# A change to a kernel

A Trainium2 kernel in raw Bass. Each change is traced through the code before it is run; then its result is given, and at the end why.

## The inputs

From the reference program:

~~~python
kernel_name = 'mk_seq_postln_d2_jaxref_r4_a4c859'
~~~

The reference program's inputs, by name, type and shape:

~~~text
L0_attn_x: float32 [2, 2048, 256]
L0_attn_q_w: float32 [256, 256]
L0_attn_k_w: float32 [256, 256]
L0_attn_v_w: float32 [256, 256]
L0_attn_o_w: float32 [256, 256]
L0_ffn_w_freq_real: float32 [256, 256]
L0_ffn_w_freq_imag: float32 [256, 256]
L0_ffn_bias: float32 [256]
L1_attn_w_qkv: float32 [256, 1536]
L1_attn_b_qkv: float32 [1536]
L1_attn_w_fc: float32 [512, 256]
L1_attn_b_fc: float32 [256]
L1_attn_gamma: float32 [256]
L1_attn_beta: float32 [256]
L1_ffn_centroids: float32 [8, 256]
L1_ffn_ln_g: float32 [8, 256]
L1_ffn_ln_b: float32 [8, 256]
L1_ffn_w1: float32 [8, 256, 1024]
L1_ffn_b1: float32 [8, 1024]
L1_ffn_w2: float32 [8, 1024, 256]
L1_ffn_b2: float32 [8, 256]
~~~

## The kernel

This version passes the check below. Parts that the changes do not touch are left out, as marked.

~~~python
from contextlib import ExitStack
import functools
import numpy as np
import concourse.bass as bass
from concourse import mybir
F32 = mybir.dt.float32
BF16 = mybir.dt.bfloat16
I32 = mybir.dt.int32
ALU = mybir.AluOpType
ACTF = mybir.ActivationFunctionType
X = mybir.AxisListType.X
P = 128
BATCHES, LENGTH, D = 2, 2048, 256
TOKENS = BATCHES * LENGTH
KC = D // P
BLOCKS = TOKENS // P
TILE = 512
BPT = TILE // P
TILES = TOKENS // TILE
HEADS, HD = 16, 16
GH = 4
GROUPS = HEADS // GH
BPB = LENGTH // P
QT = LENGTH // TILE
EXTRA = 32
TERMS = [(0, 0), (0, 1), (0, 2), (1, 0), (1, 1), (2, 0)]
MAX_ROWS = (1, 3, 5)
H1, DX = 8, 64
PAIRS = H1 * DX // P
EXPERTS, FF = 8, 1024
FC = FF // P
SLOT_TILES = BLOCKS + EXPERTS - 1
ROW = D + 2
MASKED = -1e30
GRAM_STEP = 2
FOLD_LAG = 3
FOLD_PULL, ROUTE_PULL = 1, 2
TURN_LAG = 6
PULL_A, PULL_B = 3, 1.7
NO_TOKEN = 1 << 20
REGION = TOKENS + P
SMALL = 8 + 32 + 64 + 40 + 40 + 8
ROWS_AHEAD, W1_AHEAD = 6, 3
class Signal:
    def __init__(self, nc, ctx, name, step=1):
        self.sem, self.step, self.n = ctx.enter_context(nc.semaphore(name)), step, 0
    def done(self, ins):
        ins.then_inc(self.sem, self.step)
        self.n += self.step
        return (self, self.n)
class Waits:
    def __init__(self):
        self.seen = {}
    def __call__(self, engine, *marks):
        need = {}
        for signal, n in [m for m in marks if m is not None]:
            need[signal] = max(n, need.get(signal, 0))
        for signal, n in need.items():
            if self.seen.get((id(engine), signal), 0) < n:
                engine.wait_ge(signal.sem, n)
                self.seen[(id(engine), signal)] = n
def program(nc, t, out):
    ctx = ExitStack()
    with ctx:
        pe, act, dve, pool, sp = nc.tensor, nc.scalar, nc.vector, nc.gpsimd, nc.sync
        wait = Waits()
        def signal(name, step=1):
            return Signal(nc, ctx, name, step)
        def sb(name, shape, dt=F32):
            return ctx.enter_context(nc.sbuf_tensor(name, shape, dt))
        by_pe, by_act, by_dve, by_pool = (signal(n) for n in ("by_pe", "by_act", "by_dve", "by_pool"))
        OPS = 2 * GH * LENGTH * 2
        PRING = 2 * GH
        VBYTES = BLOCKS * HEADS * (HD + 1) * 4
        big = sb("big", [P, (3 * OPS + PRING * 4096 + VBYTES) // 4])
        def carve(at, shape, dt=F32, parts=P):
            size = 2 if dt == BF16 else 4
            n = int(np.prod(shape))
            assert at % 4 == 0 and at + n * size <= 3 * OPS + PRING * 4096 + VBYTES
            v = big[0:parts, at // 4:(at + n * size) // 4]
            if dt != F32:
                v = v.bitcast(dt)
            if len(shape) > 1:
                names = " ".join(f"a{i}" for i in range(len(shape)))
                v = v.rearrange(f"p ({names}) -> p {names}", **{f"a{i}": s for i, s in enumerate(shape)})
            return v
        AT_P, AT_V = 3 * OPS, 3 * OPS + PRING * 4096
# ... lines 88 to 109 left out
        pair = [ctx.enter_context(nc.psum_tensor(f"pair{i}", [P, 2 * TILE], F32)) for i in range(2)]
        single = [ctx.enter_context(nc.psum_tensor(f"single{i}", [P, TILE], F32)) for i in range(4)]
        bank = [pair[0][:, 0:TILE], pair[0][:, TILE:], pair[1][:, 0:TILE], pair[1][:, TILE:]] + \
               [s[:, :] for s in single]
        split_dram = nc.dram_tensor("split_dram", [2, 3, D, TOKENS], BF16).ap()
        routed_dram = nc.dram_tensor("routed_dram", [EXPERTS * REGION + P, ROW], F32).ap()
        def load(dst, src, name, engine=sp):
            s = signal(name, 16)
            return s.done(engine.dma_start(dst, src))
        x_view = t["L0_attn_x"].rearrange("b (n p) d -> p (b n) d", p=P)
# ... lines 120 to 122 left out
        AT_A = 2 * OPS
# ... lines 124 to 128 left out
        AT_SPEC = OPS
# ... lines 130 to 153 left out
        PROJECT_BANKS = (2, 3, 7)
# ... lines 155 to 205 left out
        def project_tile(tile):
# ... lines 207 to 210 left out
            for side, scale in ((0, 1.0 / np.sqrt(HD)), (1, 1.0)):
                for m in range(KC):
# ... lines 213 to 228 left out
                    middle = by_act.done(act.activation(parts[s][:, 1, :], rest[s][:, :], ACTF.Copy))
                    wait(pool, middle)
                    low = by_pool.done(pool.tensor_tensor(parts[s][:, 2, :], rest[s][:, :], parts[s][:, 1, :],
                                                          ALU.subtract))
                    wait(sp, low)
                    part_free[s] = store_sig[s].done(sp.dma_start(
                        split_dram[side, :, m * P:(m + 1) * P, cols].rearrange("a p n -> p a n"), parts[s][:, :, :]))
# ... lines 236 to 258 left out
        def load_operands(u):
            b, g = units[u]
            s = u % 3
            chunk = g * GH * HD // P
            first_tile = b * LENGTH // TILE
            wait(sp, *[stored[side, chunk, first_tile + i] for side in range(2) for i in range(LENGTH // TILE)])
            if u < 3:
                if s == 1:
                    wait(sp, spectral_ready)
                if s == 2:
                    wait(sp, projected_at[TILES - 1], *part_free, v_ready[TILES - 1], part_last, padded)
                sp_src = t["c_key_rows"].bitcast(BF16)
                for h in range(GH):
                    op_sig[s].done(sp.dma_start(k_op[s][0:EXTRA, h, :], sp_src))
            else:
                wait(sp, op_free[s])
            op_sig[s].done(sp.dma_start(q_op[s][0:EXTRA, :, :, :], t["c_query_rows"].bitcast(BF16)[:, g, :, :, :]))
            for i, (q_part, k_part) in enumerate(TERMS):
                rows = slice(EXTRA + i * HD, EXTRA + (i + 1) * HD)
                q_src, k_src = (split_dram[side, part, g * GH * HD:(g + 1) * GH * HD, b * LENGTH:(b + 1) * LENGTH]
                                .rearrange("(h r) n -> r h n", h=GH) for side, part in ((0, q_part), (1, k_part)))
                op_sig[s].done(sp.dma_start(k_op[s][rows, :, :], k_src))
                for qt in range(QT):
                    op_ready[u] = op_sig[s].done(sp.dma_start(q_op[s][rows, qt, :, :],
                                                              q_src[:, :, qt * TILE:(qt + 1) * TILE]))
        ring_free = [None] * 3
        ring_at = 0
        def ring():
            nonlocal ring_at
            i = ring_at % 3
            ring_at += 1
            wait(pe, ring_free[i])
            return 4 + i, i
# ... lines 292 to 298 left out
        def max_chunks(u):
# ... lines 300 to 302 left out
            for qt in range(QT):
                pm = part_max[n_max % 2]
                reduced = None
                for r in range(BPT):
                    qb = qt * BPT + r
                    left = (r + 1) * P
                    per = max(1, TILE // left)
                    pieces = [([h], c, TILE) for h in range(GH) for c in range(qt)]
                    pieces += [(list(range(h, h + per)), qt, left) for h in range(0, GH, per)] if per in (1, 2, 4) \
                        else [([h], qt, left) for h in range(GH)]
                    for heads, c, width in pieces:
                        b, i = ring()
                        wait(pe, op_ready[u], masks_in, identb_in)
                        for n, h in enumerate(heads):
                            mm = pe.matmul(bank[b][:, n * width:(n + 1) * width],
                                           q_op[s][:, qt, h, r * P:(r + 1) * P],
                                           k_op[s][:, h, c * TILE:c * TILE + width], start=True, stop=True)
                            if c == qt:
                                mm = pe.matmul(bank[b][:, (n + 1) * width - P:(n + 1) * width], ident_b[:, :],
# ... lines 322 to 324 left out
                        reduced = ring_free[i] = by_dve.done(dve.tensor_reduce(
                            pm[:, r, heads[0]:heads[0] + len(heads), c],
                            bank[b][:, 0:len(heads) * width].rearrange("p (h n) -> p h n", n=width), X, ALU.max))
                        for n in [n for n, (at, _) in enumerate(later) if at <= ring_at][::-1]:
                            later.pop(n)[1]()
                        yield
# ... lines 331 to 336 left out
                wait(dve, negated)
                wait(pool, negated, parts_read[m])
                high = by_pool.done(pool.tensor_copy(mp[:, 0, :], neg_max[:, :]))
                wait(pool, high)
                rested = by_pool.done(pool.tensor_tensor(max_rest[:, :], neg_max[:, :], mp[:, 0, :], ALU.subtract))
                wait(pool, rested)
                middle = by_pool.done(pool.tensor_copy(mp[:, 1, :], max_rest[:, :]))
                wait(pool, middle)
                low = last_low = by_pool.done(pool.tensor_tensor(mp[:, 2, :], max_rest[:, :], mp[:, 1, :],
                                                                 ALU.subtract))
                later.append((ring_at + TURN_LAG, functools.partial(send_maxima, u, qt, m, low)))
        def send_maxima(u, qt, m, low):
# ... lines 349 to 355 left out
            copied = ring_free[i] = by_dve.done(dve.tensor_copy(max_t[m][:, :], bank[b].bitcast(BF16)[0:n, 0:P]))
            wait(sp, copied)
            for a, row in enumerate(MAX_ROWS):
                dst = q_op[u % 3][row:row + 1, qt, :, :].rearrange("o h n -> o (h n)")
                sent = max_sig[m].done(sp.dma_start(dst, max_t[m][a * GH * BPT:(a + 1) * GH * BPT, :]))
            max_rows_in[u, qt] = max_t_free[m] = sent
        pair_free = [None, None]
# ... lines 363 to 367 left out
        last_normalized = None
        normalized = {}
        def pairs_of(qt):
            out = [[(2 * i, 0, 0), (2 * i + 1, 0, TILE)] for i in range(2 * qt)]
            k = qt * BPT
            return out + [[(k, 0, 0), (k + 1, P, TILE)], [(k + 2, 2 * P, 2 * P), (k + 3, 3 * P, TILE)]]
        def pull(source, n):
            for _ in range(n):
                if next(source, StopIteration) is StopIteration:
                    return
        def products(job):
            nonlocal sums_free
            u, qt, pieces, tiles, exps, first, last = job
            b, g = units[u]
            if first:
                wait(pe, sums_free)
            for n, (kb, q0, at) in enumerate(pieces):
                wait(pe, *exps)
                for h in range(GH):
                    mm = pe.matmul(sums[32 * h:32 * h + HD + 1, q0:TILE], v_aug[:, b * BPB + kb, g * GH + h, :],
                                   p_ring[tiles[h]][:, at:at + TILE - q0], start=(first and n == 0),
                                   stop=(last and n == 1), skip_group_check=True)
                done = by_pe.done(mm)
                if n == 1:
                    for i in tiles:
                        p_free[i] = done
                    if last:
                        finish_tile(u, qt, done)
                yield
        def finish_tile(u, qt, summed):
            nonlocal sums_free, n_acc
            b, g = units[u]
            a = n_acc % 2
            n_acc += 1
            wait(act, summed, acc_free[a])
            sums_free = copied = by_act.done(act.activation(acc_t[a][:, :], sums, ACTF.Copy))
            put_off.append([3, functools.partial(divide_tile, u, qt, a, copied)])
        def divide_tile(u, qt, a, copied):
# ... lines 406 to 417 left out
            dst = tok[:, blk:blk + BPT, g * GH * HD:(g + 1) * GH * HD].rearrange("p r (h n) -> p r h n", h=GH)
            normalized[u, qt] = last_normalized = ring_free[i] = by_dve.done(dve.tensor_tensor(
                dst, view[:, :, :, 0:HD], recip_l[:, :, :].unsqueeze(3).broadcast_to([P, BPT, GH, HD]), ALU.mult))
        def all_max_chunks():
            for u in range(len(units)):
                yield from max_chunks(u)
            while later:
                later.pop(0)[1]()
        def run_put_off(force=False):
            for entry in list(put_off):
                entry[0] -= 1
                if force or entry[0] <= 0:
                    put_off.remove(entry)
                    entry[1]()
        for tile in range(QT):
            for _ in project_tile(tile):
                pass
        load_operands(0)
        spectral_ready = fold_spectral()
        load_operands(1)
        ahead = all_max_chunks()
        for tile in range(QT, TILES):
            for _ in project_tile(tile):
                pull(ahead, PULL_A)
        wait(sp, pad_set)
        padded = load(routed_dram[EXPERTS * REGION:, :], pad_row, "padded")
        load_operands(2)
        wait(dve, bank_free[7])
        sums_free = by_dve.done(dve.memset(sums, 0.0))
        for i in range(PRING):
            p_free[i] = v_ready[TILES - 1]
        for b in range(4):
            wait(pe, bank_free[b])
        waiting, put_off = None, []
        owed = 0.0
        for u in range(len(units)):
            s = u % 3
            for qt in range(QT):
                while (u, qt) not in max_rows_in:
                    pull(ahead, 1)
                pairs = pairs_of(qt)
                for n_pairs, pieces in enumerate(pairs):
                    lo, hi = pieces[0][2], pieces[1][2] + TILE - pieces[1][1]
                    work = products(waiting) if waiting else iter(())
                    tiles, exps = [], []
                    for h in range(GH):
                        ps = n_pair % 2
                        n_pair += 1
                        wait(pe, pair_free[ps], max_rows_in[u, qt])
                        for kb, q0, at in pieces:
                            mm = pe.matmul(pair[ps][:, at:at + TILE - q0], k_op[s][:, h, kb * P:(kb + 1) * P],
                                           q_op[s][:, qt, h, q0:TILE], start=True, stop=True)
                            if kb >= qt * BPT:
                                mm = pe.matmul(pair[ps][:, at:at + P], ident_b[:, :], masks[:, 0, :],
                                               start=False, stop=True, skip_group_check=True)
                        scored = by_pe.done(mm)
                        pt = n_p % PRING
                        n_p += 1
                        wait(act, scored, p_free[pt])
                        pair_free[ps] = by_act.done(act.activation(p_ring[pt][:, lo:hi], pair[ps][:, lo:hi], ACTF.Exp))
                        tiles.append(pt)
                        exps.append(pair_free[ps])
                        owed += PULL_B
                        while owed >= 1:
                            if max_unit <= u + 1:
                                pull(ahead, 1)
                            owed -= 1
                        run_put_off()
                        if h % 2:
                            pull(work, 1)
                    pull(work, 10)
                    waiting = (u, qt, pieces, tiles, exps, n_pairs == 0, n_pairs == len(pairs) - 1)
            op_free[s] = scored
            if u + 3 < len(units):
                load_operands(u + 3)
        pull(products(waiting), 10)
        run_put_off(True)
        attention_done = normalized[len(units) - 1, QT - 1]
        by_pe_last = acc_free[(n_acc - 1) % 2]
        small = sb("small", [P, SMALL])
        spectral_bias = sb("spectral_bias", [P, D])
        fc_bias = sb("fc_bias", [1, D])
        columns = sb("columns", [P, 2 * EXPERTS * KC + EXPERTS * FC])
        cent_t = sb("cent_t", [P, KC, EXPERTS])
        tile_expert = sb("tile_expert", [1, 40], I32)
        position = sb("position", [P, BLOCKS], I32)
        tile_row = sb("tile_row", [1, 40], I32)
        pad_at = sb("pad_at", [1, EXPERTS], I32)
        scores1_stat = sb("scores1_stat", [P, 3, PAIRS])
        shift = sb("shift", [P, 2, BPT])
        W_BYTES = EXPERTS * KC * FF * 4
        w1 = carve(0, [EXPERTS, KC, FF])
        w2 = carve(W_BYTES, [EXPERTS, FC, D])
        AT_X = AT_P - W_BYTES // EXPERTS
        EARLY = (AT_X - W_BYTES) * EXPERTS // W_BYTES
        attn1 = carve(AT_X, [PAIRS, P])
        attn1_t = carve(AT_X + 2048, [PAIRS, P])
        bv_wide = carve(AT_X + 4096, [PAIRS, P])
        staged = carve(AT_X + 6144, [P])
        wqk = carve(AT_P, [KC, 2 * H1 * DX])
        wfc = carve(AT_P + 8192, [PAIRS, D])
        folded_fc = carve(AT_P + 12288, [PAIRS, D])
        wv = carve(AT_P + 16384, [KC, H1 * DX])
        gram_k_row = carve(AT_P + 20480, [H1 * DX], parts=1)
        gram_k = carve(AT_P + 22528, [KC, H1 * DX])
        gram = carve(AT_P + 26624, [KC, D + 1])
        turned_x = [carve(AT_V + i * 4096, [KC, TILE]) for i in range(2)]
        ow = carve(AT_V + 8192, [KC, D])
        gamma = carve(AT_V + 8192, [D])
        beta = carve(AT_V + 9216, [D])
        channel = [carve(AT_V + 10240 + b * 2048, [KC, D]) for b in range(BATCHES)]
        pad_tile = carve(AT_V + 10240, [ROW])
        res = [carve(AT_V + 14336 + i * 4096, [BPT, D]) for i in range(2)]
        wv_t = carve(AT_V + 22528, [PAIRS, D])
        bq = carve(AT_V + 26624, [H1 * DX], parts=1)
        bk_wide = carve(AT_V + 28672, [H1 * DX])
        b2_all = carve(AT_V + VBYTES - 8192, [EXPERTS, D])
        channel_bias = [acc_t[1][:, b * D:(b + 1) * D] for b in range(BATCHES)]
        scratch = acc_t[0]
        before = scratch[:, 344:344 + P]
        wait(sp, attention_done, by_pe_last)
        wait(act, attention_done, by_pe_last)
        ow_in = load(ow[:, :, :], t["L0_attn_o_w"].rearrange("(c p) n -> p c n", p=P), "ow_in", act)
        res_sig = [signal(f"res_in{i}", 16) for i in range(2)]
        res_in = {}
        def load_x(g):
            res_in[g] = res_sig[g % 2].done(sp.dma_start(res[g % 2][:, :, :], x_view[:, g * BPT:(g + 1) * BPT, :]))
        load_x(0)
        load_x(1)
        bias_in = load(spectral_bias[:, :], t["L0_ffn_bias"].unsqueeze(0).broadcast_to([P, D]), "bias_in", act)
        stage_in = signal("stage_in", 16)
        n_g, n_f = EXPERTS * KC, EXPERTS * FC
        rows = 0
        for src in (t["L1_ffn_ln_g"].rearrange("e (c p) -> (e c) p", p=P),
                    t["L1_ffn_ln_b"].rearrange("e (c p) -> (e c) p", p=P),
                    t["L1_ffn_b1"].rearrange("e (c p) -> (e c) p", p=P),
                    t["L1_ffn_centroids"].rearrange("e (c p) -> (e c) p", p=P),
                    t["L1_attn_b_qkv"][2 * H1 * DX:].rearrange("(a p) -> a p", p=P)):
            params_in = stage_in.done(act.dma_start(staged[rows:rows + src.shape[0], :], src))
            rows += src.shape[0]
        n_staged = rows
        ch_in = signal("channel_in", 16)
        w_qkv1 = t["L1_attn_w_qkv"].rearrange("(c p) n -> p c n", p=P)
        b_qkv1 = t["L1_attn_b_qkv"].unsqueeze(0)
        ch_in.done(act.dma_start(wv[:, :, :], w_qkv1[:, :, 2 * H1 * DX:]))
        ch_in.done(act.dma_start(wqk[:, :, :], w_qkv1[:, :, 0:2 * H1 * DX]))
        ch_in.done(act.dma_start(wfc[:, :, :], t["L1_attn_w_fc"].rearrange("(h e) n -> e h n", e=P)))
        ch_in.done(act.dma_start(bq, b_qkv1[:, 0:H1 * DX]))
        ch_in.done(act.dma_start(bk_wide, b_qkv1[:, H1 * DX:2 * H1 * DX].broadcast_to([P, H1 * DX])))
        ch_in.done(act.dma_start(fc_bias[:, :], t["L1_attn_b_fc"].unsqueeze(0)))
        ch_in.done(act.dma_start(before, t["c_before"]))
        channel_in = ch_in.done(act.dma_start(small[:, :], t["c_small"]))
        w_sig = signal("experts_in", 16)
        w2_view = t["L1_ffn_w2"].rearrange("e (c p) n -> p e c n", p=P)
        def load_experts(first):
            mark = None
            if first:
                for e in range(EXPERTS):
                    mark = w_sig.done(sp.dma_start(w1[:, e, :, :],
                                                   t["L1_ffn_w1"][e].rearrange("(c p) f -> p c f", p=P)))
            for e in range(EARLY) if first else range(EARLY, EXPERTS):
                mark = w_sig.done(sp.dma_start(w2[:, e, :, :], w2_view[:, e, :, :]))
            return mark
        TURN_BANKS, PRODUCT_BANKS, ROUTE_BANK, FOLD_BANKS = (0, 1), (2, 3, 4), 5, (6, 7)
# ... lines 582 to 585 left out
        def product_bank():
            nonlocal n_mult
            n_mult += 1
            return PRODUCT_BANKS[n_mult % len(PRODUCT_BANKS)]
        def turn(g, ready):
# ... lines 591 to 594 left out
            for c, b in enumerate(TURN_BANKS):
# ... lines 596 to 599 left out
                wait(act, turned, turn_free[slot])
                bank_free[b] = by_act.done(act.activation(turned_x[slot][:, c, :], bank[b], ACTF.Copy))
            return slot, bank_free[TURN_BANKS[1]]
        def multiply(turned, weight, *ready):
            slot, copied = turned
            banks = [product_bank() for _ in range(2)]
            wait(pe, copied, *ready)
            marks = []
            for half, b in enumerate(banks):
                wait(pe, bank_free[b])
                for j in range(2):
                    r = 2 * half + j
                    for c in range(KC):
                        mm = pe.matmul(bank[b][:, j * D:(j + 1) * D], turned_x[slot][:, c, r * P:(r + 1) * P],
                                       weight[:, c, :], start=(c == 0), stop=(c == KC - 1))
                marks.append(by_pe.done(mm))
            turn_free[slot] = marks[-1]
            return banks, marks
        def add_to(dst, banks, summed, addend, *ready):
            for half, b in enumerate(banks):
                wait(dve, summed[half], *ready)
                bank_free[b] = by_dve.done(dve.tensor_tensor(
                    dst[:, 2 * half:2 * half + 2, :], bank[b].rearrange("p (j n) -> p j n", j=2), addend(half), ALU.add))
            return bank_free[banks[1]]
# ... lines 624 to 637 left out
        def norm_end(begun, srcs, dsts, engine):
# ... lines 639 to 643 left out
            if engine is dve:
                for r in range(n):
                    mark = by_dve.done(dve.tensor_scalar(dsts[r], srcs[r], moments[:, m, r, 0:1], rstd[:, m, r:r + 1],
                                                         ALU.subtract, ALU.mult))
                return mark
            shifted = by_dve.done(dve.scalar_tensor_tensor(shift[:, m, 0:n], moments[:, m, 0:n, 0], -1.0,
                                                           rstd[:, m, 0:n], ALU.mult, ALU.mult))
            wait(act, shifted)
            for r in range(n):
                mark = by_act.done(act.activation(dsts[r], srcs[r], ACTF.Identity, bias=shift[:, m, r:r + 1],
# ... lines 654 to 656 left out
        def norm_later(rows, eps, ready, then):
            begun_norms.append((norm_begin(rows, eps, ready), rows, then))
        def end_norms(left):
            while len(begun_norms) > left:
                begun, rows, then = begun_norms.pop(0)
                then(norm_end(begun, rows, rows, act))
        def group_of(g):
            return tok[:, g * BPT:(g + 1) * BPT, 0:D]
        def blocks(g):
            return [tok[:, g * BPT + r, 0:D] for r in range(BPT)]
# ... lines 667 to 669 left out
        class OutputProjection:
            def __init__(self, g):
                self.g = g
            def turn(self):
                self.turned = turn(self.g, attention_done)
            def rest(self):
                g = self.g
                banks, summed = multiply(self.turned, ow, ow_in)
                added = add_to(group_of(g), banks, summed, lambda h: res[g % 2][:, 2 * h:2 * h + 2, :], res_in[g])
                if g + 2 < TILES:
                    wait(sp, added)
                    load_x(g + 2)
                res_free[g % 2] = added
                norm_later(blocks(g), 0, added, lambda mark: x1_done.update({g: mark}))
        class SpectralMap:
            def __init__(self, g):
                self.g = g
            def turn(self):
                if self.g not in x1_done:
                    end_norms(0)
                self.turned = turn(self.g, x1_done[self.g])
            def rest(self):
                g = self.g
                banks, summed = multiply(self.turned, spectral, spectral_ready)
                added = add_to(group_of(g), banks, summed,
                               lambda h: spectral_bias[:, :].unsqueeze(1).broadcast_to([P, 2, D]), bias_in, x1_done[g])
                norm_later(blocks(g), 0, added, lambda mark: (x2_done.update({g: mark}), x2_job.update({g: n_job})))
        class ChannelMap:
            def __init__(self, g):
                self.g, self.batch = g, g * TILE // LENGTH
            def turn(self):
                if self.g not in x2_done:
                    end_norms(0)
                if self.batch not in channel_ready:
                    pull(folds, 10 ** 6, lambda: self.batch in channel_ready)
                self.turned = turn(self.g, x2_done[self.g])
            def rest(self):
                g, y = self.g, res[self.g % 2]
                banks, summed = multiply(self.turned, channel[self.batch], channel_ready[self.batch])
                added = add_to(y, banks, summed,
                               lambda h: channel_bias[self.batch].unsqueeze(1).broadcast_to([P, 2, D]), res_free[g % 2])
                wait(pool, summed[1], gram_read[self.batch], norm_params_in)
                self.shifted = by_pool.done(pool.tensor_tensor(group_of(g), group_of(g), beta.unsqueeze(1)
                                                               .broadcast_to([P, BPT, D]), ALU.add))
                norm_later([y[:, r, :] for r in range(BPT)], 1, added, self.scale)
            def scale(self, normed):
                y = res[self.g % 2]
                wait(pool, normed)
                self.scaled = by_pool.done(pool.tensor_tensor(y[:, :, :], y[:, :, :], gamma.unsqueeze(1)
                                                              .broadcast_to([P, BPT, D]), ALU.mult))
        class SecondNorm:
            def __init__(self, first):
                self.first = first
            def rest(self):
                g = self.first.g
                wait(dve, self.first.scaled, self.first.shifted)
                res_free[g % 2] = added = by_dve.done(dve.tensor_tensor(group_of(g), group_of(g), res[g % 2][:, :, :],
                                                                        ALU.add))
                norm_later(blocks(g), 0, added, lambda mark: x3_done.update({g: mark}))
        class Affinities:
            def __init__(self, g):
                self.g = g
            def turn(self):
                if self.g not in x3_done:
                    end_norms(0)
                self.turned = turn(self.g, x3_done[self.g])
            def rest(self):
                slot, copied = self.turned
                b = product_bank()
                wait(pe, copied, bank_free[b], cent_set)
                for r in range(BPT):
                    for c in range(KC):
                        mm = pe.matmul(bank[b][:, r * EXPERTS:(r + 1) * EXPERTS],
                                       turned_x[slot][:, c, r * P:(r + 1) * P], cent_t[:, c, :],
                                       start=(c == 0), stop=(c == KC - 1))
                turn_free[slot] = multiplied = by_pe.done(mm)
                place = places[self.g % 2]
                wait(dve, multiplied, placed.get(self.g - 2))
                affine[self.g] = bank_free[b] = by_dve.done(dve.tensor_copy(
                    place.affinity[:, :, :].rearrange("p b e -> p (b e)"), bank[b][:, 0:BPT * EXPERTS]))
        affine, placed = {}, {}
        cent_set = columns_set = None
        def prepare_parameters():
            nonlocal cent_set, columns_set
            b = FOLD_BANKS[0]
            wait(pe, params_in, bank_free[b])
            turned = by_pe.done(pe.transpose(bank[b][:, 0:n_staged], staged[0:n_staged, :], ident[0:n_staged, 0:n_staged]))
            wait(dve, turned)
            o = 2 * n_g + n_f
# ... lines 759 to 761 left out
            bank_free[b] = by_dve.done(dve.tensor_copy(
                bv_wide[:, :, :], bank[b][:, o + n_g:o + n_g + PAIRS].unsqueeze(2).broadcast_to([P, PAIRS, P])))
            fold_ready.append(bank_free[b])
            fold_ready.append(by_pool.done(pool.memset(attn1[:, :, :], 0.0)))
            yield
        fold_ready = []
# ... lines 768 to 783 left out
        def fold_channel(batch):
# ... lines 785 to 806 left out
            for m, b in ((KC, b0), (0, b1), (1, b0)):
# ... lines 808 to 813 left out
                gram_k_marks.append(by_dve.done(dve.scalar_tensor_tensor(
                    gram_k[:, m, :] if m < KC else gram_k_row, bk_wide[0:rows, :],
                    gram[:, m, D:D + 1] if m < KC else float(LENGTH), bank[b][0:rows, :], ALU.mult, ALU.add)))
                yield
            wait(pe, *gram_k_marks)
# ... lines 819 to 826 left out
            def each(fn, *ready):
                wait(dve, *ready)
                for rows in halves:
                    mark = by_dve.done(fn(rows, bank[b1][rows, :].rearrange("p (h n) -> p h n", h=PAIRS)[:, :, rows],
                                          attn1[rows, :, rows]))
                return mark
            def spread(rows, which):
                return scores1_stat[rows, which, :].unsqueeze(2).broadcast_to([DX, PAIRS, DX])
            most = each(lambda rows, src, dst: dve.tensor_reduce(scores1_stat[rows, 0, :], src, X, ALU.max), scored)
            below = each(lambda rows, src, dst: dve.tensor_tensor(dst, src, spread(rows, 0), ALU.subtract), most)
# ... lines 837 to 843 left out
            inverse = by_dve.done(dve.reciprocal(scores1_stat[:, 2, :], scores1_stat[:, 1, :]))
            attended = each(lambda rows, src, dst: dve.tensor_tensor(dst, dst, spread(rows, 2), ALU.mult), inverse)
            yield
            wait(pe, attended)
# ... lines 848 to 893 left out
        class Place:
            def __init__(self, at):
                n = BPT * EXPERTS
                self.affinity, self.equal, self.hot, self.place = (
                    scratch[:, at + i * n:at + (i + 1) * n].rearrange("p (b e) -> p b e", e=EXPERTS) for i in range(4))
                self.best, self.order, self.gate, self.row = (
                    scratch[:, at + 4 * n + i * BPT:at + 4 * n + (i + 1) * BPT] for i in range(4))
        places = [Place(i * 160) for i in range(2)]
        chosen = [scratch[:, 320 + i * EXPERTS:320 + (i + 1) * EXPERTS] for i in range(2)]
        chosen_g = scratch[:, 336:344]
        scatter = signal("scatter", 16)
        chosen_read = [None] * 2
        last = scattered = None
        def step(ins):
            nonlocal last
            last = by_dve.done(ins)
            wait(dve, last)
            return last
        def wide(ap, shape, axis):
            return ap.unsqueeze(axis).broadcast_to(shape)
        def route(g):
            nonlocal scattered
# ... lines 916 to 923 left out
            yield
            step(dve.tensor_tensor(w.equal, w.equal, wide(rank, shape, 1), ALU.mult))
            step(dve.tensor_reduce(w.order, w.equal, X, ALU.max))
            hot_set = step(dve.tensor_tensor(w.hot, wide(rank, shape, 1), wide(w.order, shape, 2), ALU.is_equal))
# ... lines 928 to 938 left out
            wait(dve, exped)
            step(dve.tensor_scalar(w.gate, w.gate, 1.0, 2.0, ALU.add, ALU.mult))
            wait(dve, gram_read[BATCHES - 1])
            gate_set = by_dve.done(dve.reciprocal(tok[:, group, D], w.gate))
            step(dve.tensor_reduce(chosen_g, w.hot.rearrange("p b e -> p e b"), X, ALU.add))
# ... lines 944 to 948 left out
            bank_free[b] = step(dve.tensor_tensor(w.place, counts, wide(region, shape, 1), ALU.add))
            step(dve.tensor_tensor(w.place, w.place, w.hot, ALU.mult))
            step(dve.tensor_reduce(w.row, w.place, X, ALU.add))
            placed[g] = step(dve.tensor_copy(position[:, group], w.row))
            wait(pool, placed[g], gate_set, numbered, x3_done[g])
            for blk in range(g * BPT, (g + 1) * BPT):
                scattered = scatter.done(pool.indirect_dma_start(
                    routed_dram, bass.IndirectOffsetOnAxis(ap=position[:, blk:blk + 1], axis=0), tok[:, blk, :], None))
            yield
        chosen_set = {0: by_dve.done(dve.memset(chosen[0], 0.0))}
        wait(dve, chosen_set[0])
        def all_routes():
            for g in range(TILES):
                while g not in affine:
                    yield
                yield from route(g)
        def pull(source, n, until=lambda: False):
            for _ in range(n):
                if until() or next(source, StopIteration) is StopIteration:
                    return
        def all_folds():
            yield from prepare_parameters()
            yield from prepare_values()
            for batch in range(BATCHES):
                yield from fold_channel(batch)
        jobs = []
# ... lines 975 to 986 left out
        turning[0].turn()
        n_turned = 1
        experts_early = experts_in = None
        for n, job in enumerate(jobs):
            n_job = n
            if not isinstance(job, SecondNorm):
                if n_turned < len(turning):
                    turning[n_turned].turn()
                    n_turned += 1
            pull(folds, FOLD_PULL)
            job.rest()
            if n == 4:
                experts_early = load_experts(True)
            if isinstance(job, OutputProjection) and job.g == TILES - 1:
                wait(act, turn_free[(n_turned - 1) % 2], turn_free[n_turned % 2])
                par_in = signal("norm_params_in", 16)
                par_in.done(act.dma_start(gamma, t["L1_attn_gamma"].unsqueeze(0).broadcast_to([P, D])))
                norm_params_in = par_in.done(act.dma_start(beta, t["L1_attn_beta"].unsqueeze(0).broadcast_to([P, D])))
            end_norms(1)
            pull(folds, FOLD_PULL)
            pull(routes, ROUTE_PULL)
            if isinstance(job, ChannelMap) and job.g == TILES // BATCHES:
                wait(pool, turn_free[0], turn_free[1])
                by_pool.done(pool.memset(pad_tile[:, 0:D + 1], 0.0))
                pad_tile_set = by_pool.done(pool.memset(pad_tile[:, D + 1:ROW].bitcast(I32), NO_TOKEN))
            if experts_in is None and BATCHES - 1 in channel_ready:
                wait(sp, channel_ready[BATCHES - 1])
                experts_in = load_experts(False)
                b2_in = load(b2_all[:, :, :], t["L1_ffn_b2"].unsqueeze(0).broadcast_to([P, EXPERTS, D]), "b2_in")
        pull(routes, 10 ** 6)
        final_f = [carve(AT_V + i * 1280, [40, EXPERTS]) for i in range(2)]
        used = carve(AT_V + 2560, [EXPERTS, 32])
        cross = carve(AT_V + 3584, [EXPERTS, EXPERTS])
        tiles_of, first_tile, count, weight, ends = (carve(AT_V + 3840 + i * 32, [EXPERTS]) for i in range(5))
        tile_f, row_f = (carve(AT_V + 4000 + i * 160, [40]) for i in range(2))
        wait(pe, chosen_set[TILES], bank_free[ROUTE_BANK])
        counted = by_pe.done(pe.matmul(bank[ROUTE_BANK][:, 0:EXPERTS], ones[:, :], chosen[TILES % 2], start=True, stop=True))
        wait(dve, counted, *turn_free)
        step(dve.tensor_copy(count, bank[ROUTE_BANK][:, 0:EXPERTS]))
        pads_set = step(dve.tensor_tensor(pad_at[:, :], count[0:1, :], region[0:1, :], ALU.add))
        pad_sig = [signal(f"pads{i}", 16) for i in range(2)]
        pads = [None, None]
        for e in range(EXPERTS):
            queue = (sp, act)[e % 2]
            wait(queue, pads_set, pad_tile_set)
            at = queue.value_load(pad_at[0:1, e:e + 1], min_val=e * REGION, max_val=e * REGION + TOKENS)
            pads[e % 2] = pad_sig[e % 2].done(queue.dma_start(routed_dram[bass.ds(at, P), :], pad_tile[:, :]))
        shape = [P, EXPERTS, 32]
        step(dve.tensor_tensor(used[:, :, :], wide(count, shape, 2), wide(k128, shape, 1), ALU.is_gt))
        step(dve.tensor_reduce(tiles_of, used[:, :, :], X, ALU.add))
        shape = [P, EXPERTS, EXPERTS]
        step(dve.tensor_tensor(cross[:, :, :], wide(tiles_of, shape, 1), earlier.rearrange("p (a b) -> p a b", a=EXPERTS),
                               ALU.mult))
        step(dve.tensor_reduce(first_tile, cross[:, :, :], X, ALU.add))
        step(dve.tensor_tensor(ends, tiles_of, first_tile, ALU.add))
        shape = [P, 40, EXPERTS]
        over, weighed = final_f
        step(dve.tensor_tensor(over[:, :, :], wide(ends, shape, 1), wide(numbers, shape, 2), ALU.is_le))
        step(dve.tensor_reduce(tile_f, over[:, :, :], X, ALU.add))
        expert_set = step(dve.tensor_scalar(tile_expert[:, :], tile_f[0:1, :], float(EXPERTS - 1), None, ALU.min))
        step(dve.tensor_scalar(weight, tiles_of, -float(P), float(REGION), ALU.mult, ALU.add))
        step(dve.tensor_tensor(weighed[:, :, :], over[:, :, :], wide(weight, shape, 1), ALU.mult))
        step(dve.tensor_reduce(row_f, weighed[:, :, :], X, ALU.add))
        step(dve.tensor_tensor(row_f, row_f, slot_row, ALU.add))
        rows_set = step(dve.tensor_scalar(tile_row[:, :], row_f[0:1, :], float(EXPERTS * REGION), None, ALU.min))
        at = AT_V
        xs = [carve(at + i * ROW * 4, [ROW]) for i in range(ROWS_AHEAD)]
        at += ROWS_AHEAD * ROW * 4
        xn = [carve(at + i * 1024, [D]) for i in range(2)]
        at += 2048
        xln_t = [carve(at + i * 1024, [KC, P]) for i in range(2)]
        at += 2048
        hidden_t = [carve(at + i * 4096, [FC, P]) for i in range(2)]
        at += 8192
        mixed = [carve(at + i * 1024, [D]) for i in range(2)]
        at += 2048
        final = [carve(at + i * 1024, [D]) for i in range(2)]
        at += 2048
        assert at <= AT_V + VBYTES - 8192
        tok_flat = tok[:, :, :].rearrange("p b n -> p (b n)")
        w1_now = [tok_flat[:, i * KC * FF:(i + 1) * KC * FF].rearrange("p (c f) -> p c f", c=KC) for i in range(W1_AHEAD)]
        out_rows = out.rearrange("b n d -> (b n) d")
        xs_sig = [signal(f"rows_in{i}", 16) for i in range(ROWS_AHEAD)]
        w1_sig = [signal(f"w1_now{i}", 16) for i in range(W1_AHEAD)]
        xs_in, w1_in, turned_at, hidt_at, hid_at, norm_at = {}, {}, {}, {}, {}, {}
        xs_free, w1_free, xln_free, hidt_free, final_free = ([rows_set] * ROWS_AHEAD, [None] * W1_AHEAD, [None] * 2, [None] * 2,
                                                             [None] * 2)
        for b in range(8):
            bank_free[b] = rows_set
        out_sig = [signal(f"out{i}", 16) for i in range(2)]
        regs = {}
        def expert(engine, name, i):
            if (name, i) not in regs:
                wait(engine, expert_set)
                regs[name, i] = engine.value_load(tile_expert[0:1, i:i + 1], min_val=0, max_val=EXPERTS - 1)
            return regs[name, i]
        def fetch(i):
            wait(sp, rows_set)
            at = sp.value_load(tile_row[0:1, i:i + 1], min_val=0, max_val=EXPERTS * REGION)
            wait(sp, scattered, padded, *pads, xs_free[i % ROWS_AHEAD])
            xs_in[i] = xs_sig[i % ROWS_AHEAD].done(sp.dma_start(xs[i % ROWS_AHEAD], routed_dram[bass.ds(at, P), :]))
        def fetch_w1(i):
            s = i % W1_AHEAD
            e = expert(sp, "sp", i)
            wait(sp, scattered, experts_early, experts_in, w1_free[s])
            w1_in[i] = w1_sig[s].done(sp.dma_start(
                w1_now[s][:, :, :].rearrange("p c f -> p (c f)"),
                w1[:, bass.ds(e, 1), :, :].rearrange("p a c f -> p (a c f)")))
        def normalise(i):
            rows = [xs[i % ROWS_AHEAD][:, 0:D]]
            norm_at[i] = norm_end(norm_begin(rows, 0, xs_in[i]), rows, [xn[i % 2]], dve)
        def turn_tile(i):
# ... lines 1099 to 1108 left out
            for c in range(KC):
                bank_free[b] = by_dve.done(dve.tensor_scalar(
                    xln_t[s][:, c, :], bank[b][:, c * P:(c + 1) * P], cols_g[:, c, bass.ds(e, 1)],
                    cols_b[:, c, bass.ds(e, 1)], ALU.mult, ALU.add))
            turned_at[i] = bank_free[b]
        def hide(i):
# ... lines 1115 to 1148 left out
        def unhide(i):
            s = i % 2
            b = 6 + s
            e = expert(pe, "pe", i)
            wait(pe, bank_free[b], *hidt_at[i], experts_in)
            for f in range(FC):
                mm = pe.matmul(bank[b][:, 0:D], hidden_t[s][:, f, :],
                               w2[:, bass.ds(e, 1), f, :].rearrange("p a n -> p (a n)"),
                               start=(f == 0), stop=(f == FC - 1))
            hidt_free[s] = by_pe.done(mm)
            return hidt_free[s]
        def finish(i, summed):
# ... lines 1161 to 1170 left out
            done = norm_end(norm_begin([mixed[s]], 2, added), [mixed[s]], [final[s]], dve)
            wait(pool, done)
            final_free[s] = xs_free[i % ROWS_AHEAD] = out_sig[s].done(pool.indirect_dma_start(
                out_rows, bass.IndirectOffsetOnAxis(ap=row[:, D + 1:D + 2].bitcast(I32), axis=0), final[s], None,
# ... lines 1175 to 1187 left out
        for i in range(SLOT_TILES):
# ... lines 1189 to 1203 left out
            if i + ROWS_AHEAD < SLOT_TILES:
                fetch(i + ROWS_AHEAD)
        wait(pool, *final_free)
        wait(sp, *final_free)
def bf16_bits(a):
    return (np.ascontiguousarray(a, np.float32).view(np.uint32) >> 16).astype(np.uint16)
def bf16_parts(a):
    out = []
    for _ in range(3):
        part = (np.asarray(a, np.float32).view(np.uint32) & np.uint32(0xFFFF0000)).view(np.float32)
        out.append(part)
        a = (np.asarray(a, np.float32) - part).astype(np.float32)
    return out
# ... lines 1217 to 1246 left out
def kernel(**inputs):
# ... lines 1248 to 1252 left out
    for name, a in {**inputs, **constants()}.items():
        arrays[f"in_{name}"] = a = _np.ascontiguousarray(a)
        t[name] = nc.dram_tensor(f"in_{name}", a.shape, mybir.dt.from_np(a.dtype), kind="ExternalInput").ap()
    out = nc.dram_tensor("out", (BATCHES, LENGTH, D), F32, kind="ExternalOutput").ap()
# ... lines 1257 to 1260 left out
~~~

## The check

Each version is built for the chip and then run in the instruction-level simulator with its race detector on. The run must end, and the outputs must be finite and agree with the reference within bounds. A version can fail by a data race, a semaphore race, a deadlock, NaN or inf, wrong values, a read of memory that it has not written, or a refusal by the build. The simulator fills memory that was never written with NaN and refuses most reads of bytes that still belong to an earlier tile.

## Change 1, to the kernel above

~~~diff
--- before.py
+++ after.py
@@ -448,6 +448,13 @@
             p_free[i] = v_ready[TILES - 1]
         for b in range(4):
             wait(pe, bank_free[b])
+        spectral_bias = sb("spectral_bias", [P, D])
+        ow = carve(AT_V + 4096, [KC, D])
+        res = [carve(AT_V + 6144 + i * 4096, [BPT, D]) for i in range(2)]
+        res_sig = [signal(f"res_in{i}", 16) for i in range(2)]
+        res_in = {}
+        def load_x(g):
+            res_in[g] = res_sig[g % 2].done(sp.dma_start(res[g % 2][:, :, :], x_view[:, g * BPT:(g + 1) * BPT, :]))
         waiting, put_off = None, []
         owed = 0.0
         for u in range(len(units)):
@@ -490,12 +497,17 @@
             op_free[s] = scored
             if u + 3 < len(units):
                 load_operands(u + 3)
+            if u == GROUPS + 1:
+                wait(sp, normalized[GROUPS - 1, QT - 1])
+                load_x(0)
+                load_x(1)
+                ow_in = load(ow[:, :, :], t["L0_attn_o_w"].rearrange("(c p) n -> p c n", p=P), "ow_in")
+                bias_in = load(spectral_bias[:, :], t["L0_ffn_bias"].unsqueeze(0).broadcast_to([P, D]), "bias_in")
         pull(products(waiting), 10)
         run_put_off(True)
         attention_done = normalized[len(units) - 1, QT - 1]
         by_pe_last = acc_free[(n_acc - 1) % 2]
         small = sb("small", [P, SMALL])
-        spectral_bias = sb("spectral_bias", [P, D])
         fc_bias = sb("fc_bias", [1, D])
         columns = sb("columns", [P, 2 * EXPERTS * KC + EXPERTS * FC])
         cent_t = sb("cent_t", [P, KC, EXPERTS])
@@ -521,13 +533,11 @@
         gram_k_row = carve(AT_P + 20480, [H1 * DX], parts=1)
         gram_k = carve(AT_P + 22528, [KC, H1 * DX])
         gram = carve(AT_P + 26624, [KC, D + 1])
-        turned_x = [carve(AT_V + i * 4096, [KC, TILE]) for i in range(2)]
-        ow = carve(AT_V + 8192, [KC, D])
-        gamma = carve(AT_V + 8192, [D])
-        beta = carve(AT_V + 9216, [D])
-        channel = [carve(AT_V + 10240 + b * 2048, [KC, D]) for b in range(BATCHES)]
-        pad_tile = carve(AT_V + 10240, [ROW])
-        res = [carve(AT_V + 14336 + i * 4096, [BPT, D]) for i in range(2)]
+        turned_x = [carve(AT_V + at, [KC, TILE]) for at in (0, 14336)]
+        gamma = carve(AT_V + 4096, [D])
+        beta = carve(AT_V + 5120, [D])
+        channel = [carve(AT_V + 18432 + b * 2048, [KC, D]) for b in range(BATCHES)]
+        pad_tile = carve(AT_V + 18432, [ROW])
         wv_t = carve(AT_V + 22528, [PAIRS, D])
         bq = carve(AT_V + 26624, [H1 * DX], parts=1)
         bk_wide = carve(AT_V + 28672, [H1 * DX])
@@ -537,14 +547,6 @@
         before = scratch[:, 344:344 + P]
         wait(sp, attention_done, by_pe_last)
         wait(act, attention_done, by_pe_last)
-        ow_in = load(ow[:, :, :], t["L0_attn_o_w"].rearrange("(c p) n -> p c n", p=P), "ow_in", act)
-        res_sig = [signal(f"res_in{i}", 16) for i in range(2)]
-        res_in = {}
-        def load_x(g):
-            res_in[g] = res_sig[g % 2].done(sp.dma_start(res[g % 2][:, :, :], x_view[:, g * BPT:(g + 1) * BPT, :]))
-        load_x(0)
-        load_x(1)
-        bias_in = load(spectral_bias[:, :], t["L0_ffn_bias"].unsqueeze(0).broadcast_to([P, D]), "bias_in", act)
         stage_in = signal("stage_in", 16)
         n_g, n_f = EXPERTS * KC, EXPERTS * FC
         rows = 0
@@ -713,16 +715,16 @@
                                                                .broadcast_to([P, BPT, D]), ALU.add))
                 norm_later([y[:, r, :] for r in range(BPT)], 1, added, self.scale)
             def scale(self, normed):
-                y = res[self.g % 2]
-                wait(pool, normed)
-                self.scaled = by_pool.done(pool.tensor_tensor(y[:, :, :], y[:, :, :], gamma.unsqueeze(1)
-                                                              .broadcast_to([P, BPT, D]), ALU.mult))
+                self.normed = normed
         class SecondNorm:
             def __init__(self, first):
                 self.first = first
             def rest(self):
                 g = self.first.g
-                wait(dve, self.first.scaled, self.first.shifted)
+                wait(dve, self.first.normed)
+                scaled = by_dve.done(dve.tensor_tensor(res[g % 2][:, :, :], res[g % 2][:, :, :], gamma.unsqueeze(1)
+                                                       .broadcast_to([P, BPT, D]), ALU.mult))
+                wait(dve, scaled, self.first.shifted)
                 res_free[g % 2] = added = by_dve.done(dve.tensor_tensor(group_of(g), group_of(g), res[g % 2][:, :, :],
                                                                         ALU.add))
                 norm_later(blocks(g), 0, added, lambda mark: x3_done.update({g: mark}))
@@ -1017,8 +1019,8 @@
         final_f = [carve(AT_V + i * 1280, [40, EXPERTS]) for i in range(2)]
         used = carve(AT_V + 2560, [EXPERTS, 32])
         cross = carve(AT_V + 3584, [EXPERTS, EXPERTS])
-        tiles_of, first_tile, count, weight, ends = (carve(AT_V + 3840 + i * 32, [EXPERTS]) for i in range(5))
-        tile_f, row_f = (carve(AT_V + 4000 + i * 160, [40]) for i in range(2))
+        tiles_of, first_tile, count, weight, ends = (carve(AT_V + 14336 + i * 32, [EXPERTS]) for i in range(5))
+        tile_f, row_f = (carve(AT_V + 14496 + i * 160, [40]) for i in range(2))
         wait(pe, chosen_set[TILES], bank_free[ROUTE_BANK])
         counted = by_pe.done(pe.matmul(bank[ROUTE_BANK][:, 0:EXPERTS], ones[:, :], chosen[TILES % 2], start=True, stop=True))
         wait(dve, counted, *turn_free)
~~~

### Trace

1. The diff, hunk by hunk.
- Before the attention loop: `spectral_bias`, `ow` (AT_V+4096), `res` (AT_V+6144 and +10240), `res_sig`, `res_in` and `load_x` are now defined here.
- At the end of iteration `u == GROUPS + 1`: SP waits on `normalized[GROUPS - 1, QT - 1]`, then loads x groups 0 and 1, `ow` and `spectral_bias`.
- After attention: the old `spectral_bias` is removed. `turned_x` moves to 0 and 14336, `gamma`/`beta` to 4096/5120, `channel` to 18432 and 20480, `pad_tile` to 18432.
- The old loads, two of them on ACT, are removed.
- `ChannelMap.scale` only stores `normed`. `SecondNorm.rest` does the gamma multiply on DVE.
- `tiles_of` and its four neighbours move to 14336, `tile_f`/`row_f` to 14496 and 14656.

2. Left out: the bodies of `turn`, `norm_begin`, `fold_channel`, `prepare_values`, `divide_tile` (part), `norm_end` (part), the `units` and `v_aug` definitions and the job order. Nothing is assumed from them beyond what printed uses show.

3. Early loads over live data? VBYTES = 32·16·17·4 = 34816. `v_aug[:, b * BPB + kb, g * GH + h, :]` with four-byte elements gives 1088 bytes a block, so batch 0 fills 0..17408 and batch 1 fills 17408..34816, if the carve follows the index order. `ow` is 4096..6144 and `res` is 6144..14336, all inside batch 0. If units run batch by batch, which `GROUPS - 1` and the early start of unit 0 fit, units 0..3 read batch 0.

4. Does the SP wait cover those reads? `normalized[3, 3]` is a DVE mark from `divide_tile`, which receives `copied`. `copied` is an ACT mark made after `wait(act, summed, acc_free[a])`, and `summed` is the PE mark of the last product of that tile. Matmuls complete in program order, so all batch 0 products precede it. At the end of u = 5 the key exists: the put-off divide of unit 3 ran during unit 4. Units 6 and 7 read only from 17408 up. The overlap is ordered on that layout.

5. Can SP stall there? The awaited mark belongs to a unit two iterations back and needs no later SP instruction. For u = 5, `u + 3 < len(units)` is 8 < 8, so no operand load follows; later `send_maxima` DMAs queue behind a wait that can be met. No cycle.

6. Readers of the moved loads: `multiply(self.turned, ow, ow_in)`, `res_in[g]` and `bias_in` are waited where used. Each new signal is still created once. `spectral_bias` has its own allocation, of unchanged size.

7. Post-attention map: turned_x[0] 0..4096, gamma and beta 4096..6144 (over `ow`), res 6144..14336, turned_x[1] 14336..18432, channel 18432..22528, wv_t 22528..26624. The pieces abut. Gamma's DMA is issued after ACT waits on both `turn_free` marks once the last output projection is multiplied, which covers the reads of `ow`.

8. `pad_tile` is 258·4 = 1032 bytes over channel[0], as in its old pairing. It is written after ChannelMap 4, with Pool waiting on both `turn_free` marks; batch 0 products are earlier on PE.

9. Final phase: `final_f`, `used` and `cross` end at 3840, inside turned_x[0]; the five small arrays and two rows cover 14336..14816, inside turned_x[1]. `wait(dve, counted, *turn_free)` covers both. xs takes 0..6192, and so overlaps gamma and beta; SP waits `rows_set`, which follows the DVE gamma reads and, through `shifted`, the Pool beta reads. hidden_t (10288..18480) and mixed (18480..20528) overlap `pad_tile`, but they follow `xs_in`, whose DMA waits `*pads`. These are closed.

10. The DVE multiply: `res` is fp32 SBUF and gamma is a broadcast of `[P, D]`; both start at partition 0, so it is legal. `wait(dve, scaled, self.first.shifted)` orders the following add after it. `normed` is set at the point where `scaled` used to be set, so the attribute exists.

11. Who orders DVE against gamma's load? The writer is `par_in.done(act.dma_start(gamma, ...))`, the first 16 of `norm_params_in`; beta's mark is 32. The only printed wait is `wait(pool, summed[1], gram_read[self.batch], norm_params_in)`. The old gamma multiply stood later on Pool, behind that wait. The new reader runs on DVE after `wait(dve, self.first.normed)` alone, and `self.first.shifted`, which would carry Pool's wait across, is awaited after the gamma read.

12. Could `normed` carry it? It is a by_act mark. ACT waits on DVE's `shifted` bias, and DVE waited on PE sums and `res_free`. ACT issued the gamma DMA, but the Trainium skill on DMA says the completion semaphore is the ordering an author has; issuing gives none. A hidden Pool instruction inside the norm, issued after ChannelMap's Pool wait and waited on by DVE or ACT, would close the gap. No printed line shows one.

13. First trip: ChannelMap(0) issues Pool's wait, its add, then `norm_later`. A later SecondNorm(0) reads gamma on DVE. If the norm stays on DVE and ACT, DVE's history then holds no trace of count 32. For the next groups, DVE has waited on the first `shifted`, so only the first multiply is exposed. In time, gamma probably lands long before; that gives right values but not an order.

14. Weighing: slots, early loads and the final-phase overlaps close on printed waits. The remaining fault is SecondNorm(0)'s gamma read, unordered with the ACT-issued DMA write of AT_V+4096..5120. The forecast is a data race reported there, with the doubt that an unseen Pool step in the norm might supply the order.

Verdict before the run: it fails with a data race (chance of passing: 40 in 100).

### Result

The version failed with a data race.

~~~text
RaceCondition: Single-core race (core 0)
READ(big) without proper synchronization with prior op WRITE(big) that updates norm_params_in to 16, but this READ only waited on norm_params_in >= 0. The prior op is SDMA packets on HWDGE queue of Activation (qActDynamicHW) engines 0,1,2,3,4,5,6,7,8,9,10,11,12,13,14,15 (#23 on engine 0).
Prior Instruction I-13100 : ACT DMACopy wait:S[by_pe]>=2268 out=[dt.float32@big_set+33792:[[41472, 128], [1, 256]]] in=[dt.float32@in_L1_attn_gamma_set:[[0, 128], [1, 256]]] queue=qActDynamicHW mode=Copy oob_is_err=True cce_op=AluOpType.bypass single_packet=False ant_dge_precooked=True  update:S[norm_params_in]+=16
Current Instruction I-13476 : DVE TensorTensor wait:S[by_act]>=890 out=[dt.float32@big_set+34304:[[41472, 128], [1, 1024]]] in=[dt.float32@big_set+34304:[[41472, 128], [1, 1024]], dt.float32@big_set+33792:[[41472, 128], [0, 4], [1, 256]]] op=AluOpType.mult  update:S[by_dve]++1
~~~

## Trying a fix

Step 11 found it. The prior write at `big_set+33792`, byte AT_V+4096, is gamma's ACT DMA, taking `norm_params_in` to 16. The DVE multiply on `res[0]` (`big_set+34304`) waits only for `by_act` 890. DVE needs `norm_params_in` before that multiply; its mark, 32, counts both loads.

~~~diff
--- before.py
+++ after.py
@@ -722,5 +722,5 @@
             def rest(self):
                 g = self.first.g
-                wait(dve, self.first.normed)
+                wait(dve, self.first.normed, norm_params_in)
                 scaled = by_dve.done(dve.tensor_tensor(res[g % 2][:, :, :], res[g % 2][:, :, :], gamma.unsqueeze(1)
                                                        .broadcast_to([P, BPT, D]), ALU.mult))
~~~

The multiply then starts only after both parameter loads have landed, and `Waits` drops the repeat for later groups. ACT issues those DMAs before any SecondNorm is emitted, and `ChannelMap.rest` already uses the same name, so it exists and no cycle appears. No space or count changes. The remaining risk is a second race in the moved carves, hidden behind this one; the printed waits appear to cover their reuse. Chance of passing: 87 in 100.

The patched version passed the check.

The run confirms the cause: with `norm_params_in` on the DVE wait the message is gone and the check passes; the patched version was not run on a chip. The patch cures the fault and gives up no part of the change. Gamma and beta share one signal, so the multiply also waits for beta; their increments can mix, and only 32 shows that gamma has landed. Awaiting `self.first.shifted` before the multiply should also carry the order across, since Pool issues that add behind its own wait for 32, but the multiply would then wait for Pool's add as well (not run).

## Why change 1 failed

The Trainium skill's page on DMA states the deciding rule: the full completion increment is what shows that the data has landed, so an order on the issuing engine's compute work cannot stand in for it.

In the passing kernel the multiply stood in `scale` on Pool, queued behind the wait that `ChannelMap.rest` had already put there.

On a chip nothing forbids DVE reading old bytes at `AT_V + 4096`, formerly `ow`; the long interval makes it improbable (not run).

The trace in hindsight. The forecast was right. Steps 11 and 12 decided it and hold: step 11 found the reader without its wait, and step 12 rightly refused `normed` as an order; the failing run settles its doubt, since no hidden Pool step in the norm supplied one. Recounted: 32·16·17·4 = 34816; `res` ends at 14336, `turned_x[1]` at 18432; `ROW` is 258 elements, 1032 bytes, and six rows take 6192. Steps 3 and 4 leaned on the unseen `units` order and `v_aug` layout, a condition that step 14 dropped when it said that the early loads close on printed waits. Step 9's order of `hidden_t` and `mixed` after `xs_in` runs partly through left-out lines, and step 13's "probably lands long before" is a guess; the patched version's pass supports the ordering of the early loads in the simulator.

To carry over. When an operation moves to another engine, list the waits, DMA completions among them, that its old queue had already met and that its operands rest on. Check that the new engine meets each one before the operation, directly or through a mark that follows it; a mark awaited after the operation does not count.
